# adaLN-modulated gated linear recurrence with a top-one routed expert feed-forward

A Trainium2 kernel in raw Bass, and a series of changes to it. Each change is traced through the code, then its result is given.

The kernel runs one instruction stream per engine inside `nc.Block()` and orders them by named semaphores. A software pipeline over `NC` chunks of 256 tokens from each of the two sequences normalises, projects, convolves, scans, gates and projects back; the Tensor engine's results pass through PSUM to the Scalar and Vector engines, and GpSimd does part of the elementwise work. Each chunk is then normalised into `h2`, scored against the expert centroids in `psA`, given row numbers by `places`, and scattered from the two halves of `pay` to `rows_d` by indirect DMA. When all rows are written, the Sync engine fetches `NP` pages of 128 rows into a ring of six. Each page goes through one expert's two matmuls and is scattered to the output.

## The inputs

The reference program's inputs, by name, type and shape:

~~~text
L0_attn_x: float32 [2, 2048, 128]
L0_attn_Wi: float32 [384, 128]
L0_attn_conv_w: float32 [192, 1, 4]
L0_attn_conv_b: float32 [192]
L0_attn_Wg: float32 [384, 192]
L0_attn_bg: float32 [384]
L0_attn_forget_base: float32 [192]
L0_attn_Wo: float32 [128, 192]
L0_ffn_centroids: float32 [8, 128]
L0_ffn_ln_g: float32 [8, 128]
L0_ffn_ln_b: float32 [8, 128]
L0_ffn_w1: float32 [8, 128, 512]
L0_ffn_b1: float32 [8, 512]
L0_ffn_w2: float32 [8, 512, 128]
L0_ffn_b2: float32 [8, 128]
L0_c: float32 [2, 128]
L0_wmod: float32 [128, 768]
~~~

## The kernel

This version passes the check below. Parts that the changes do not touch are left out, as marked.

~~~python
from contextlib import ExitStack
import concourse.bass as bass
from concourse import mybir
ALU = mybir.AluOpType
ACT = mybir.ActivationFunctionType
AX = mybir.AxisListType
F32 = mybir.dt.float32
BF16 = mybir.dt.bfloat16
I32 = mybir.dt.int32
U32 = mybir.dt.uint32
P = 128
EPS = 1e-5
CONV_B, BG_F, BG_I, FORGET, CONV_W, LN_G, LN_B, COND, CENT, SMALL = 0, 3, 6, 9, 12, 24, 32, 40, 42, 50
def ge(eng, sem, value):
    if isinstance(value, int) and value <= 0:
        return
    eng.wait_ge(sem, value)
def ge_apart(eng, sem, value, passed):
    ge(eng, sem, value)
    if not isinstance(value, int):
        eng.sem_inc(passed, 1)
def adaln_block_kernel(nc, x_d, WiT_d, WgT_d, WoT_d, small_d, w1_d, b1_d, w2_d, b2_d, wmod_d, out_d):
    B, T, D = x_d.shape
    HID = WgT_d.shape[0]
    E, _, F = w1_d.shape
    TC = 256
    NC = T // TC
    NJ = TC // P
    NI = B * NJ
    NT = B * T // P
    HH = HID - P
    FJ = F // P
    G = 3
    NP = NT + E - 1
    RING = 6
    HALF = RING // 2
    PAY = 2 * D + 4
    REG = B * T + P
    NM = 4 * G
    assert B == 2 and HH == 64 and D == P and T % TC == 0 and (NP - 3) % RING == 0
    ctx = ExitStack()
    with ctx:
        def sb(name, shape, dt=F32):
            return ctx.enter_context(nc.sbuf_tensor(name, shape, dt))
        def ps(name):
            return ctx.enter_context(nc.psum_tensor(name, [P, 512], F32))
        def sem(name):
            return ctx.enter_context(nc.semaphore(name))
        rows_d = nc.dram_tensor("rows_d", [E * REG + (E - 1) * P, PAY], F32, kind="Internal").ap()
# ... lines 50 to 74 left out
        gaB = sb("gaB", [P, B, D])
        sbB = sb("sbB", [P, B, D])
        cbB = sb("cbB", [P, B, D])
        gbB = sb("gbB", [P, B, D])
# ... lines 79 to 99 left out
        gh = sb("gh", [P, G, TC])
        h2 = sb("h2", [P, NI, D])
        h2T = sb("h2T", [P, NI, P])
        pay = sb("pay", [P, 2, NI, PAY])
        am = sb("am", [P, NI])
        oh = sb("oh", [P, 2, NI, E])
        em = sb("em", [P, NI])
        O = sb("O", [P, B, NC * NJ, E], BF16)
# ... lines 108 to 111 left out
        placef = sb("placef", [P, NI])
        placei = sb("placei", [P, 2, NI], U32)
        s8 = sb("s8", [P, 4, E])
        s8i = sb("s8i", [P, 2, E], I32)
# ... lines 116 to 138 left out
        s_ew, s_out = sem("experts_in"), sem("out_written")
        s_id0, s_const, s_zero, s_iota = sem("ident_zeroed"), sem("ident"), sem("zeroed"), sem("iotas")
        s_cond, s_silu, s_siluB, s_mod, s_modev = sem("cond_tanh"), sem("silu"), sem("siluB"), sem("mod_mm"), sem("mod_copied")
        s_prep, s_dexp, s_decay, s_wog, s_wgd = sem("prep"), sem("decay_exp"), sem("decay"), sem("wo_gated"), sem("wg_diag")
        s_st = [sem(f"ln{n}_stats") for n in range(3)]
        s_mv = [sem(f"ln{n}_mean_var") for n in range(3)]
        s_ve = [sem(f"ln{n}_var_eps") for n in range(3)]
        s_rs = [sem(f"ln{n}_rstd") for n in range(3)]
        s_n1, s_xt, s_hT = sem("n1"), sem("x_turned"), sem("hT")
        s_mm, s_ev = sem("proj_mm"), sem("proj_read")
        s_up, s_conv, s_a, s_sq, s_y, s_beta = sem("u_copied"), sem("conv"), sem("alpha"), sem("alpha_sq"), sem("one_less_sq"), sem("beta")
        s_v, s_xin, s_scan, s_carry, s_g = sem("gated_beta"), sem("rec_in"), sem("scan"), sem("carry"), sem("gelu_h")
        s_rank, s_place, s_dest, s_ids = sem("ranks_mm"), sem("place_steps"), sem("destinations"), sem("token_numbers")
        s_op, s_x1, s_n2, s_h2m, s_h2 = sem("wo_mm"), sem("x1"), sem("n2"), sem("h2_scaled"), sem("h2")
        s_rm, s_r, s_xn = sem("gb_h2"), sem("resid"), sem("xn")
        s_h2p, s_h2T, s_aff, s_am, s_ar = sem("h2_turned"), sem("h2T"), sem("aff_mm"), sem("aff_max"), sem("aff_read")
        s_rt, s_O, s_row = sem("route_steps"), sem("onehot"), [sem(f"rows_written{h}") for h in range(2)]
        s_dummy, s_free = sem("empty_pages_written"), sem("free_rows")
        s_tab, s_tabs = sem("table_steps"), sem("tables")
        s_passed = [sem(f"{e}_passed") for e in ("dve", "pool", "sp")]
        s_six = sem("scatter_index")
        s_gat = [sem(f"gathered{q}") for q in range(RING)]
        s_sct = [sem(f"scattered{q}") for q in range(RING)]
        s_pt, s_pxT, s_p1, s_ph, s_pht, s_phT, s_p2 = (sem("page_turned"), sem("page_xT"), sem("page_mm1"),
            sem("page_h"), sem("page_h_turned"), sem("page_hT"), sem("page_mm2"))
        s_al, s_t1 = [sem(f"page_alpha{h}") for h in range(2)], [sem(f"page_y{h}") for h in range(2)]
        s_ta, s_gs, s_t2, s_o = sem("page_tanh"), sem("page_gate"), sem("page_yg"), sem("page_out")
        def first_in(c):
            return 0 if c == 0 else NM * c - 6
        def first_gate(c):
            return first_in(c + 1) + 6 if c + 1 < NC else first_in(c) + NM
        def tm(s):
            return bass.ds(s * TC, TC)
        def table(eng, tab, k, n, top):
            return nc.values_load_multi_w_load_instructions(
                tab[0:1, bass.ds(k, n)], engines=[eng.engine], min_val=0, max_val=top,
                skip_runtime_bounds_check_because="the counts that the tables are made of add up to the tokens")[1]
        def experts(eng, k, n):
            return table(eng, eoi, k, n, E - 1)
        def bc(ap, n):
            return ap.unsqueeze(1).to_broadcast([P, n, ap.shape[-1]])
        block = ctx.enter_context(nc.Block())
        @block.sync
        def _(sp):
            sp.dma_start(small[:, :], small_d).then_inc(s_small, 16)
            sp.dma_start(wmod[:, :], wmod_d).then_inc(s_wmod, 16)
            def load_x(c):
                for b in range(B):
                    sp.dma_start(xs[:, c, b * NJ:(b + 1) * NJ, :],
                                 x_d[b, c * TC:(c + 1) * TC, :].rearrange("(j p) d -> p j d", p=P)).then_inc(s_x[c], 16)
            load_x(0)
# ... lines 190 to 199 left out
            sp.dma_start(b2B[:, :], b2_d.partition_broadcast(P)).then_inc(s_ew, 16)
            sp.wait_ge(s_iota, 2)
            for k in range(E - 1):
                sp.dma_start(rows_d[E * REG + k * P:E * REG + (k + 1) * P, :], empty[:, :]).then_inc(s_dummy, 16)
            sp.wait_ge(s_conv, 9 * NC)
            sp.dma_start(w2.rearrange("p (n d) -> p n d", d=D),
                         w2_d.rearrange("e (j p) d -> p (e j) d", p=P)).then_inc(s_ew, 16)
            sp.wait_ge(s_g, NC)
            sp.dma_start(b1B, b1_d.partition_broadcast(P)).then_inc(s_ew, 16)
            sp.wait_ge(s_free, 1)
            free = table(sp, freei, 0, E, E * REG - P)
            for e in range(E):
                sp.dma_start(rows_d[bass.ds(free[e], P), :], empty[:, :]).then_inc(s_dummy, 16)
            def fetch(k, q, row):
                sp.dma_start(pg[:, q, :], rows_d[bass.ds(row, P), :]).then_inc(s_gat[q], 16)
            sp.wait_ge(s_dummy, 16 * (2 * E - 1))
            for h in range(2):
                sp.wait_ge(s_row[h], 16 * NT // 2)
            sp.wait_ge(s_tabs, 2)
            starts = table(sp, rowi, 0, RING, E * REG + (E - 2) * P)
            for k in range(RING):
                fetch(k, k, starts[k])
            with sp.Fori(1, NP // RING) as lap:
                starts = table(sp, rowi, lap * RING, RING, E * REG + (E - 2) * P)
                for q in range(RING):
                    ge_apart(sp, s_o, lap * RING - RING + q + 1, s_passed[2])
                    ge_apart(sp, s_six, lap * RING - RING + q + 1, s_passed[2])
                    fetch(lap * RING + q, q, starts[q])
            first = NP // RING * RING
            starts = table(sp, rowi, first, NP % RING, E * REG + (E - 2) * P)
            for k in range(first, NP):
                sp.wait_ge(s_o, k - RING + 1)
# ... lines 232 to 234 left out
        def _(pe):
# ... lines 236 to 243 left out
            def turn_x(c):
                for b in range(B):
                    ge(pe, s_h2T, 2 * (c - 5) + b + 1)
                    ge(pe, s_n1, NI * c + NJ * (b + 1))
                    for j in range(NJ):
                        mm = pe.transpose(psT[b][:, j * P:(j + 1) * P], n1[:, b * NJ + j, :], ident[:, :])
                    mm.then_inc(s_xt, 1)
            def project(n, parts):
                ge(pe, s_ev, n - G + 1)
                for out, lhsT, rhs, start, stop in parts:
                    mm = pe.matmul(out, lhsT, rhs, start=start, stop=stop, skip_group_check=True)
                mm.then_inc(s_mm, 1)
            def project_in(c):
                ge(pe, s_hT, 2 * c + 2)
                first = first_in(c)
                for k in range(6):
                    ch = HID * (1 - k // 3)
                    ring = psM[k % G]
                    g = k % 3
                    if g < 2:
                        project(first + k % 6, [(ring[:, 0:TC], WiT[:, ch:ch + P], hT[:, g, :], True, True)])
                    else:
                        project(first + k % 6, [(ring[b * HH:(b + 1) * HH, 0:TC], WiT[:, ch + P:ch + HID], hT[:, b, :], True, True)
                                       for b in range(B)])
            def project_gates(c):
                ge(pe, s_conv, 9 * c + 9)
                first = first_gate(c)
                for k in range(6, 12):
                    o = HID * ((k - 6) // 3)
                    ring = psM[k % G]
                    g = k % 3
                    if g < 2:
                        half = slice(g * HH, (g + 1) * HH)
                        project(first + k % 6, [(ring[:, 0:TC], WgA[:, o:o + P], uc[:, c % 3, g, :], True, False),
                                       (ring[:, 0:TC], WgH[half, o:o + P], uc[half, c % 3, 2, :], False, True)])
                    else:
                        project(first + k % 6, [(ring[:, 0:TC], WgD[:, (k - 6) // 3, :], uc[:, c % 3, 2, :], True, False)]
                                + [(ring[b * HH:(b + 1) * HH, 0:TC], WgA[:, o + P:o + HID], uc[:, c % 3, b, :], False, True)
                                   for b in range(B)])
            def project_out(c):
                ge(pe, s_g, c + 1)
                ge(pe, s_x1, 2 * c)
                for b in range(B):
                    half = slice(b * HH, (b + 1) * HH)
                    for j in range(NJ):
                        out = psO[b][:, j * D:(j + 1) * D]
                        pe.matmul(out, gh[:, b, j * P:(j + 1) * P], WoAg[:, b, :], start=True, stop=False)
                        mm = pe.matmul(out, gh[half, 2, j * P:(j + 1) * P], WoHg[half, :], start=False, stop=True)
                    mm.then_inc(s_op, 1)
            def turn_h2(c):
                for b in range(B):
                    ge(pe, s_h2, 2 * c + b + 1)
                    ge(pe, s_hT, 2 * min(c + 4, NC - 1) + b + 1)
                    for j in range(NJ):
                        mm = pe.transpose(psT[b][:, j * P:(j + 1) * P], h2[:, b * NJ + j, :], ident[:, :])
                    mm.then_inc(s_h2p, 1)
            def affinities(c):
                ge(pe, s_ar, c)
                ge(pe, s_place, 4 * (c - 1) + 2)
                for b in range(B):
                    ge(pe, s_h2T, 2 * c + b + 1)
                    for j in range(NJ):
                        i = b * NJ + j
                        mm = pe.matmul(psA[:, i * E:(i + 1) * E], h2T[:, i, :], small[:, CENT:CENT + E],
                                       start=True, stop=True)
                mm.then_inc(s_aff, 1)
            def ranks(c):
                ge(pe, s_O, 2 * c + 2)
                ge(pe, s_place, 4 * c)
                ge(pe, s_ar, c + 1)
                onehot = lambda i: O[:, i // NJ, c * NJ + i % NJ, :]
                for i in range(NI + 1):
                    out = psA[:, (NI + i) * E:(NI + i + 1) * E]
                    for n in range(i):
                        mm = pe.matmul(out, ones[:, :], onehot(n), start=(n == 0), stop=(n == NI - 1))
                    if i < NI:
                        mm = pe.matmul(out, below[:, :], onehot(i), start=(i == 0), stop=True)
                mm.then_inc(s_rank, 1)
            pe.wait_ge(s_const, 1)
            for s in range(-2, NC + 3):
                if 0 <= s + 1 < NC:
                    if s < 0:
                        pe.wait_ge(s_wi, 16)
                    project_in(s + 1)
                if s >= 3:
                    if s == 3:
                        pe.wait_ge(s_iota, 2)
                    ranks(s - 3)
                if 0 <= s < NC:
                    if s == 0:
                        pe.wait_ge(s_wg, 48)
                        pe.wait_ge(s_wgd, 4)
                    project_gates(s)
                if 0 <= s - 1 < NC:
                    if s == 1:
                        pe.wait_ge(s_wog, 3)
                    project_out(s - 1)
                if s + 2 < NC:
                    turn_x(s + 2)
                if 0 <= s - 2 < NC:
                    turn_h2(s - 2)
                    affinities(s - 2)
            def turn_page(k, q, lap):
                pe.wait_ge(s_gat[q], 16 * (lap + 1))
                ge(pe, s_pxT, k)
                pe.transpose(psT[0][:, 0:P], pg[:, q, 0:D], ident[:, :]).then_inc(s_pt, 1)
            def up_page(k, e):
                pe.wait_ge(s_pxT, k + 1)
                ge(pe, s_ph, k)
                pe.matmul(psH[:, :], xT, w1[:, bass.ds(e * F, F)], start=True, stop=True).then_inc(s_p1, 1)
            def turn_h(k):
                pe.wait_ge(s_ph, k + 1)
                ge(pe, s_phT, k)
                for j in range(FJ):
                    mm = pe.transpose(psHT[:, j * P:(j + 1) * P], hs[:, j * P:(j + 1) * P], ident[:, :])
                mm.then_inc(s_pht, 1)
            def down_page(k, q, lap, e):
                pe.wait_ge(s_phT, k + 1)
                ge(pe, s_t1[q % 2], HALF * lap + q // 2)
                for j in range(FJ):
                    mm = pe.matmul(psY[q % 2][:, 0:D], hTs[:, j * P:(j + 1) * P], w2[:, bass.ds(e * F + j * D, D)],
                                   start=(j == 0), stop=(j == FJ - 1))
                mm.then_inc(s_p2, 1)
# ... lines 367 to 372 left out
            def page(k, q, lap, es):
                turn_h(k)
                if not isinstance(k, int) or k + 1 < NP:
                    up_page(k + 1, es[q + 1])
                if not isinstance(k, int) or k + 2 < NP:
                    turn_page(k + 2, (q + 2) % RING, lap + (q + 2) // RING)
                down_page(k, q, lap, es[q])
# ... lines 380 to 389 left out
        def _(act):
# ... lines 391 to 394 left out
            def scale_hT(c):
                for b in range(B):
                    ge(act, s_xt, 2 * c + b + 1)
                    if c:
                        ge(act, s_mm, first_in(c - 1) + 6)
                    act.activation(hT[:, b, :], psT[b][:, 0:TC], ACT.Identity, bias=modT[:, b:b + 1],
                                   scale=modT[:, 2 + b:3 + b]).then_inc(s_hT, 1)
# ... lines 402 to 413 left out
            def read_gates(c):
                for k in range(6, 12):
                    g = k % 3
                    ge(act, s_mm, first_gate(c) + k - 5)
                    if k == 9:
                        ge(act, s_v, c)
                    act.activation((tf if k < 9 else ti)[:, g, :], psM[k % G][:, 0:TC], ACT.Tanh,
                                   bias=bgh[:, k - 6:k - 5], scale=0.5).then_inc(s_ev, 1)
            def alpha(c):
                ge(act, s_scan, 3 * c)
                for g in range(G):
                    ge(act, s_ev, first_gate(c) + 1 + g)
                    act.activation(av[:, g, :], tf[:, g, :], ACT.Exp, bias=decay[:, 4, g:g + 1],
                                   scale=decay[:, 4, g:g + 1]).then_inc(s_a, 1)
                ge(act, s_a, 3 * c + 3)
                act.activation(tf[:, :, :], av[:, :, :], ACT.Square).then_inc(s_sq, 1)
            def beta(c):
                ge(act, s_y, c + 1)
                act.activation(bt[:, :, :], bt[:, :, :], ACT.Sqrt, bias=epsc[:, :]).then_inc(s_beta, 1)
            def copy_h2T(c):
                for b in range(B):
                    ge(act, s_h2p, 2 * c + b + 1)
                    ge(act, s_aff, c)
                    act.activation(h2T[:, b * NJ:(b + 1) * NJ, :].rearrange("p j t -> p (j t)"), psT[b][:, 0:TC],
                                   ACT.Copy).then_inc(s_h2T, 1)
            for s in range(-2, NC + 2):
                if 0 <= s + 1 < NC:
                    if s < 0:
                        act.wait_ge(s_zero, 1)
                    read_in(s + 1)
                if 0 <= s < NC:
                    if s == 0:
                        act.wait_ge(s_prep, 5)
                    read_gates(s)
                    if s == 0:
                        act.wait_ge(s_decay, 8)
                        act.wait_ge(s_iota, 1)
                    alpha(s)
                if s + 2 < NC:
                    if s < -1:
                        act.wait_ge(s_modev, 2)
                    scale_hT(s + 2)
                if s >= 2:
                    copy_h2T(s - 2)
                if 0 <= s < NC:
                    beta(s)
            def scale_page(k, e):
                act.wait_ge(s_pt, k + 1)
                ge(act, s_p1, k)
                act.activation(xT, psT[0][:, 0:P], ACT.Identity, bias=small[:, bass.ds(LN_B + e, 1)],
                               scale=small[:, bass.ds(LN_G + e, 1)]).then_inc(s_pxT, 1)
            def page(k, q, lap, es):
                act.wait_ge(s_pht, k + 1)
                ge(act, s_p2, k)
                act.activation(hTs, psHT[:, :], ACT.Relu).then_inc(s_phT, 1)
                if not isinstance(k, int) or k + 2 < NP:
                    scale_page(k + 2, es[q + 2])
                act.wait_ge(s_gat[q], 16 * (lap + 1))
                ge(act, s_al[q % 2], HALF * lap + q // 2)
                act.activation(ta[:, q % 2:q % 2 + 1], pg[:, q, 2 * D:2 * D + 1], ACT.Tanh, scale=0.5).then_inc(s_ta, 1)
# ... lines 474 to 487 left out
        def _(dve):
            v = dve
            steps = [0]
            def prep(ins):
                ins.then_inc(s_prep, 1)
                steps[0] += 1
                v.wait_ge(s_prep, steps[0])
            v.wait_ge(s_small, 16)
            prep(v.tensor_scalar(decay[:, 0, :], small[:, FORGET:FORGET + G], -1.0, None, ALU.mult))
            prep(v.tensor_tensor(decay[:, 3, :], small[:, FORGET:FORGET + G], decay[:, 0, :], ALU.max))
            prep(v.tensor_scalar(decay[:, 0, :], decay[:, 3, :], -1.0, None, ALU.mult))
            prep(v.tensor_scalar(bgh[:, :], small[:, BG_F:BG_F + 2 * G], 0.5, None, ALU.mult))
            prep(v.tensor_scalar(decay[:, 3, :], small[:, FORGET:FORGET + G], 0.0, -4.0, ALU.max, ALU.mult))
            v.wait_ge(s_cond, 1)
            v.scalar_tensor_tensor(out=silu[:, :], in0=silu[:, :], scalar=1.0, in1=small[:, COND:COND + B],
                                   op0=ALU.add, op1=ALU.mult).then_inc(s_silu, 1)
            v.wait_ge(s_silu, 1)
            v.tensor_scalar(silu[:, :], silu[:, :], 0.5, None, ALU.mult).then_inc(s_silu, 1)
            v.wait_ge(s_silu, 2)
            v.wait_ge(s_iota, 1)
            for b in range(B):
                v.tensor_scalar(siluB[:, b, :], zeros[:, :], 0.0, silu[:, b:b + 1], ALU.mult,
                                ALU.add).then_inc(s_siluB, 1)
            v.wait_ge(s_mod, 1)
            v.tensor_copy(modT[:, 0:2], psA[:, 0:2]).then_inc(s_modev, 1)
            v.tensor_scalar(modT[:, 2:4], psA[:, 2:4], 1.0, None, ALU.add).then_inc(s_modev, 1)
            def ln_stats(n, c, tile):
                for i in range(NI):
                    v.bn_stats(st[:, n, i, :], tile(i)).then_inc(s_st[n], 1)
                ge_apart(v, s_st[n], NI * c + NI, s_passed[0])
                for i in range(NI):
                    v.bn_aggr(mv[:, n, i, :], st[:, n, i, :]).then_inc(s_mv[n], 1)
            def ln_out(n, c, tile, out, done):
                ge(v, s_rs[n], c + 1)
                for i in range(NI):
                    v.tensor_scalar(out(i), tile(i), mv[:, n, i, 0:1], rs[:, n, i:i + 1], ALU.subtract,
                                    ALU.mult).then_inc(done, 1)
            def conv(c):
                ge(v, s_ev, first_in(c) + 3)
                ge(v, s_up, 3 * c + 3)
                for n in range(1, 4):
                    for g in range(G):
                        ge(v, s_conv, 9 * c + 3 * n + g - 5)
                        w = CONV_W + 3 * (3 - n) + g
                        v.scalar_tensor_tensor(out=uc[:, c % 3, g, :], in0=up[:, g, bass.ds(c * TC + 3 - n, TC)],
                                               scalar=small[:, w:w + 1], in1=uc[:, c % 3, g, :], op0=ALU.mult,
                                               op1=ALU.add).then_inc(s_conv, 1)
            def residual(c):
                for b in range(B):
                    ge(v, s_op, 2 * c + b + 1)
                    xb = xs[:, c, b * NJ:(b + 1) * NJ, :].rearrange("p j d -> p (j d)")
                    v.tensor_tensor(xb, xb, psO[b][:, 0:NJ * D], ALU.add).then_inc(s_x1, 1)
                v.wait_ge(s_x1, 2 * c + 2)
            def modulated(c):
                ge(v, s_h2p, 2 * c)
                ge(v, s_rm, 2 * c)
                ln_out(1, c, lambda i: xs[:, c, i, :], lambda i: h2[:, i, :], s_n2)
            def shift(c):
                for b in range(B):
                    ge(v, s_h2m, 2 * c + b + 1)
                    hb = h2[:, b * NJ:(b + 1) * NJ, :]
                    v.tensor_tensor(hb, hb, bc(sbB[:, b, :], NJ), ALU.add).then_inc(s_h2, 1)
                v.wait_ge(s_h2, 2 * c + 2)
            def rows(c):
                ge(v, s_row[c % 2], 16 * NI * (c // 2))
                ln_out(2, c, lambda i: h2[:, i, :], lambda i: pay[:, c % 2, i, 0:D], s_xn)
                for b in range(B):
                    ge(v, s_rm, 2 * c + b + 1)
                    rb = pay[:, c % 2, b * NJ:(b + 1) * NJ, D:2 * D]
                    v.tensor_tensor(rb, rb, xs[:, c, b * NJ:(b + 1) * NJ, :], ALU.add).then_inc(s_r, 1)
            def gate_input(c):
                ge(v, s_beta, c + 1)
                v.scalar_tensor_tensor(out=vx[:, :, :], in0=ti[:, :, :], scalar=1.0, in1=bt[:, :, :],
                                       op0=ALU.add, op1=ALU.mult).then_inc(s_v, 1)
            def recur(c):
                ge(v, s_xin, c + 1)
                ge(v, s_g, c)
                for g in range(G):
                    if isinstance(c, int) and c == 0:
                        first = 0.0
                    else:
                        first = hc[:, g:g + 1]
                        if g == 0:
                            ge(v, s_carry, c)
                    v.tensor_tensor_scan(hh[:, g, :], av[:, g, :], vx[:, g, :], first, ALU.mult,
                                         ALU.add).then_inc(s_scan, 1)
                ge(v, s_scan, 3 * c + 3)
                v.tensor_copy(hc[:, :], hh[:, :, TC - 1]).then_inc(s_carry, 1)
            def route(c):
                ge(v, s_aff, c + 1)
                aff = psA[:, 0:NI * E].rearrange("p (i e) -> p i e", e=E)
                v.tensor_reduce(am[:, :], aff, AX.X, ALU.max).then_inc(s_am, 1)
                ge(v, s_am, c + 1)
                v.tensor_copy(pay[:, c % 2, :, 2 * D], am[:, :]).then_inc(s_rt, 1)
                v.tensor_tensor(oh[:, 0, :, :], aff, am[:, :].unsqueeze(2).to_broadcast([P, NI, E]),
                                ALU.is_equal).then_inc(s_ar, 1)
                ge(v, s_ar, c + 1)
                v.tensor_tensor(oh[:, 1, :, :], oh[:, 0, :, :], bc(iotaE[:, :], NI), ALU.mult).then_inc(s_rt, 1)
                ge(v, s_rt, 3 * c + 2)
                v.tensor_reduce(em[:, :], oh[:, 1, :, :], AX.X, ALU.min).then_inc(s_rt, 1)
                ge(v, s_rt, 3 * c + 3)
                for b in range(B):
                    v.tensor_tensor(O[:, b, bass.ds(c * NJ, NJ), :], bc(iotaE[:, :], NJ),
                                    em[:, b * NJ:(b + 1) * NJ].unsqueeze(2).to_broadcast([P, NJ, E]),
                                    ALU.is_equal).then_inc(s_O, 1)
            def gates_of_modulation():
                for b in range(B):
                    v.wait_ge(s_mod, 2 + b)
                    prep(v.tensor_copy(gaB[:, b, :], psO[b][:, 0:D]))
                    prep(v.tensor_copy(sbB[:, b, :], psO[b][:, D:2 * D]))
                    prep(v.tensor_scalar(cbB[:, b, :], psO[b][:, 2 * D:3 * D], 1.0, None, ALU.add))
                    v.tensor_copy(gbB[:, b, :], psO[b][:, 3 * D:4 * D]).then_inc(s_modev, 1)
                v.wait_ge(s_modev, 2 + B)
                for gate in (gaB, gbB):
                    prep(v.tensor_scalar(mtmp[:, 0, :, :], gate[:, :, :], -1.0, None, ALU.mult))
                    prep(v.tensor_tensor(mtmp[:, 0, :, :], mtmp[:, 0, :, :], gate[:, :, :], ALU.max))
                    prep(v.tensor_scalar(mtmp[:, 0, :, :], mtmp[:, 0, :, :], 0.25, None, ALU.max))
                    prep(v.tensor_scalar(mtmp[:, 1, :, :], gate[:, :, :], 0.0, 2.0, ALU.is_ge, ALU.mult))
                    prep(v.scalar_tensor_tensor(out=gate[:, :, :], in0=mtmp[:, 1, :, :], scalar=-1.0,
                                                in1=mtmp[:, 0, :, :], op0=ALU.add, op1=ALU.mult))
                prep(v.tensor_tensor(gbdiff[:, :], gbB[:, 1, :], gbB[:, 0, :], ALU.subtract))
                v.wait_ge(s_wo, 48)
                v.scalar_tensor_tensor(out=WoAg[:, :, :], in0=gaB[:, :, :], scalar=0.5, in1=bc(WoA[:, :], B),
                                       op0=ALU.mult, op1=ALU.mult).then_inc(s_wog, 1)
                for b in range(B):
# ... lines 613 to 615 left out
            def decays():
                v.wait_ge(s_wg, 48)
                v.wait_ge(s_zero, 1)
                for n in range(2):
                    o = HID * n + P
                    for b in range(B):
                        half = slice(b * HH, (b + 1) * HH)
                        v.tensor_copy(WgD[half, n, half], WgH[half, o:o + HH]).then_inc(s_wgd, 1)
                v.wait_ge(s_dexp, 1)
                z, s, s2, acc = decay[:, 1, :], decay[:, 0, :], decay[:, 2, :], decay[:, 4, :]
                prep(v.tensor_scalar(s2, z, 2.0, None, ALU.add))
                prep(v.reciprocal(s2, s2))
                prep(v.tensor_tensor(s, z, s2, ALU.mult))
                prep(v.tensor_tensor(s2, s, s, ALU.mult))
                prep(v.tensor_scalar(acc, s2, 1.0 / 17, 1.0 / 15, ALU.mult, ALU.add))
                done = 0
                for n in (13, 11, 9, 7, 5, 3, 1):
                    v.tensor_tensor(acc, acc, s2, ALU.mult).then_inc(s_decay, 1)
                    done += 1
                    v.wait_ge(s_decay, done)
                    prep(v.tensor_scalar(acc, acc, 1.0 / n, None, ALU.add))
                prep(v.tensor_tensor(acc, acc, s, ALU.mult))
                v.scalar_tensor_tensor(out=acc, in0=acc, scalar=-8.0, in1=decay[:, 3, :], op0=ALU.mult,
                                       op1=ALU.add).then_inc(s_decay, 1)
            def places(c):
                ge(v, s_rank, c + 1)
                by_e = lambda a: a.rearrange("p (i e) -> p i e", e=E)
                v.tensor_tensor(by_e(place[:, :]), by_e(psA[:, NI * E:2 * NI * E]), bc(base[:, :], NI),
                                ALU.add).then_inc(s_place, 1)
                v.wait_ge(s_place, 4 * c + 1)
                v.tensor_tensor(base[:, :], base[:, :], psA[:, 2 * NI * E:(2 * NI + 1) * E], ALU.add).then_inc(s_place, 1)
                by_t = place[:, :].rearrange("p (b j e) -> p b j e", b=B, e=E)
                v.tensor_tensor(by_t, by_t, O[:, :, bass.ds(c * NJ, NJ), :], ALU.mult).then_inc(s_place, 1)
                v.wait_ge(s_place, 4 * c + 3)
                v.tensor_reduce(placef[:, :], by_e(place[:, :]), AX.X, ALU.add).then_inc(s_place, 1)
                v.wait_ge(s_place, 4 * c + 4)
                ge(v, s_row[c % 2], 16 * NI * (c // 2))
                v.tensor_copy(placei[:, c % 2, :], placef[:, :]).then_inc(s_dest, 1)
            for s in range(-2, NC + 3):
                ahead = lambda i: xs[:, s + 2, i, :]
                if 0 <= s - 1 < NC:
                    gate_input(s - 1)
                if 0 <= s - 2 < NC:
                    modulated(s - 2)
                if s + 2 < NC:
                    v.wait_ge(s_x[s + 2], 32)
                    ln_stats(0, s + 2, ahead)
                if 0 <= s + 1 < NC:
                    conv(s + 1)
                if s >= 3:
                    if s == 3:
                        v.wait_ge(s_iota, 2)
                    places(s - 3)
                if 0 <= s - 1 < NC:
                    recur(s - 1)
                if 0 <= s - 2 < NC:
                    shift(s - 2)
                    ln_stats(2, s - 2, lambda i: h2[:, i, :])
                if s + 2 < NC:
                    ge(v, s_xt, 2 * (s + 2))
                    ln_out(0, s + 2, ahead, lambda i: n1[:, i, :], s_n1)
                if 0 <= s - 1 < NC:
                    residual(s - 1)
                    ln_stats(1, s - 1, lambda i: xs[:, s - 1, i, :])
                if 0 <= s - 2 < NC:
                    rows(s - 2)
                    route(s - 2)
                if s == -2:
                    decays()
                if s == 0:
                    gates_of_modulation()
            tb = [0]
            def tab(ins):
                ins.then_inc(s_tab, 1)
                tb[0] += 1
                v.wait_ge(s_tab, tb[0])
            v.tensor_copy(freei[:, :], base[:, :]).then_inc(s_free, 1)
            pages, pend, wide = (s8[:, n, :] for n in range(3))
            tab(v.tensor_scalar(s8i[:, 0, :], base[:, :], float(P - 1), None, ALU.add))
            tab(v.tensor_scalar(s8i[:, 1, :], s8i[:, 0, :], 7, None, ALU.logical_shift_right))
            tab(v.tensor_copy(pages, s8i[:, 1, :]))
            tab(v.scalar_tensor_tensor(out=pages, in0=iotaE[:, :], scalar=-float(REG // P), in1=pages, op0=ALU.mult,
                                       op1=ALU.add))
            tab(v.tensor_scalar(pages, pages, -float(E * (REG // P)), None, ALU.add))
            tab(v.tensor_tensor_scan(pend, onesf[:, :], pages, 0.0, ALU.mult, ALU.add))
            tab(v.tensor_tensor(ends[:, :, :], iotaP[:, :].unsqueeze(2).to_broadcast([P, NP, E]),
                                pend.unsqueeze(1).to_broadcast([P, NP, E]), ALU.is_ge))
            tab(v.tensor_reduce(eof[:, 0, :], ends[:, :, :], AX.X, ALU.add))
            v.tensor_scalar(eoi[:, :], eof[:, 0, :], float(E - 1), None, ALU.min).then_inc(s_tabs, 1)
            tab(v.tensor_scalar(wide, pages, -float(P), float(REG), ALU.mult, ALU.add))
            tab(v.tensor_tensor(endw[:, :, :], ends[:, :, :], wide.unsqueeze(1).to_broadcast([P, NP, E]), ALU.mult))
# ... lines 707 to 709 left out
            def bias_h(k, e):
                v.wait_ge(s_p1, k + 1)
                ge(v, s_pht, k)
                v.tensor_tensor(hs, psH[:, :], b1B[:, bass.ds(e * F, F)], ALU.add).then_inc(s_ph, 1)
# ... lines 714 to 747 left out
        def _(pool):
# ... lines 749 to 755 left out
            g.memset(epsc[:, :], 1e-6)
            g.memset(mhalf[:, :], -0.5).then_inc(s_iota, 1)
            g.wait_ge(s_id0, 1)
            g.affine_select(out=ident[:, :], in_=ident[:, :], compare_op=ALU.not_equal, fill=1.0, base=0,
                            pattern=[[-1, P]], channel_multiplier=1).then_inc(s_const, 1)
            def rstd(n, c):
                ge_apart(g, s_mv[n], NI * c + NI, s_passed[1])
                g.tensor_scalar(ve[:, n, :], mv[:, n, :, 1], EPS, None, ALU.add).then_inc(s_ve[n], 1)
                ge(g, s_ve[n], c + 1)
                g.tensor_tensor(rs[:, n, :], ve[:, n, :], mhalf[:, :], ALU.pow).then_inc(s_rs[n], 1)
            def modulate(c):
                for b in range(B):
                    ge(g, s_n2, NI * c + NJ * (b + 1))
                    hb = h2[:, b * NJ:(b + 1) * NJ, :]
                    g.tensor_tensor(hb, hb, bc(cbB[:, b, :], NJ), ALU.mult).then_inc(s_h2m, 1)
            def gate_h2(c):
                ge(g, s_row[c % 2], 16 * NI * (c // 2))
                rstd(2, c)
                for b in range(B):
                    ge(g, s_h2, 2 * c + b + 1)
                    g.tensor_tensor(pay[:, c % 2, b * NJ:(b + 1) * NJ, D:2 * D], h2[:, b * NJ:(b + 1) * NJ, :],
                                    bc(gbB[:, b, :], NJ), ALU.mult).then_inc(s_rm, 1)
                    g.iota(pay[:, c % 2, b * NJ:(b + 1) * NJ, 2 * D + 1], pattern=[[P, NJ]], base=b * T + c * TC,
                           channel_multiplier=1, allow_small_or_imprecise_dtypes=True).then_inc(s_ids, 1)
            def dispatch(c, tiles):
                ge(g, s_ids, 2 * c + 2)
                ge(g, s_xn, NI * c + NI)
                ge(g, s_r, 2 * c + 2)
                ge(g, s_rt, 3 * c + 1)
                ge(g, s_dest, c + 1)
                for i in tiles:
                    g.indirect_dma_start(out=rows_d, out_offset=bass.IndirectOffsetOnAxis(
                        ap=placei[:, c % 2, i:i + 1], axis=0), in_=pay[:, c % 2, i, :], in_offset=None).then_inc(s_row[c % 2], 16)
            def one_less_square(c):
                ge(g, s_sq, c + 1)
                ge(g, s_v, c)
                g.tensor_scalar(bt[:, :, :], tf[:, :, :], -1.0, 1.0, ALU.mult, ALU.add).then_inc(s_y, 1)
            def rec_input(c):
                ge(g, s_v, c + 1)
                g.tensor_tensor(vx[:, :, :], vx[:, :, :], uc[:, c % 3, :, :], ALU.mult).then_inc(s_xin, 1)
            def gated(c):
                ge(g, s_scan, 3 * c + 3)
                ge(g, s_op, 2 * c)
                g.tensor_tensor(gh[:, :, :], gg[:, :, tm(c)], hh[:, :, :], ALU.mult).then_inc(s_g, 1)
            rstd(0, 0)
            g.wait_ge(s_zero, 1)
            g.affine_select(out=below[:, :], in_=below[:, :], compare_op=ALU.is_gt, fill=0.0, base=0,
                            pattern=[[1, P]], channel_multiplier=-1)
            g.memset(pay[:, :, :, 2 * D + 3], 0.0)
            for b in range(B):
                g.memset(pay[:, :, b * NJ:(b + 1) * NJ, 2 * D + 2], float(b))
            g.memset(empty[:, 0:2 * D + 1], 0.0)
            g.memset(empty[:, 2 * D + 2:PAY], 0.0)
            g.memset(empty[:, 2 * D + 1:2 * D + 2], float(2 * B * T))
            g.iota(iotaE[:, :], pattern=[[1, E]], base=-E, channel_multiplier=0, allow_small_or_imprecise_dtypes=True)
            g.iota(iotaP[:, :], pattern=[[1, NP]], base=0, channel_multiplier=0, allow_small_or_imprecise_dtypes=True)
            g.iota(base[:, :], pattern=[[REG, E]], base=0, channel_multiplier=0, allow_small_or_imprecise_dtypes=True)
            g.memset(onesf[:, :], 1.0).then_inc(s_iota, 1)
            for s in range(-1, NC + 3):
                if 0 <= s - 1 < NC:
                    rec_input(s - 1)
                if 0 <= s - 2 < NC:
                    modulate(s - 2)
                if s + 2 < NC:
                    rstd(0, s + 2)
                if s >= 3:
                    dispatch(s - 3, range(0, NI // 2))
                if 0 <= s - 1 < NC:
                    gated(s - 1)
                if s >= 3:
                    dispatch(s - 3, range(NI // 2, NI))
                if 0 <= s < NC:
                    one_less_square(s)
                if 0 <= s - 2 < NC:
                    gate_h2(s - 2)
                if 0 <= s - 1 < NC:
                    rstd(1, s - 1)
            def scatter(k, q, lap):
                ge_apart(g, s_gat[q], 16 * (lap + 1), s_passed[1])
                ge_apart(g, s_sct[q], 16 * lap, s_passed[1])
                g.tensor_copy(six[:, q:q + 1], pg[:, q, 2 * D + 1:2 * D + 2]).then_inc(s_six, 1)
                g.wait_ge(s_six, k + 1)
                ge_apart(g, s_o, k + 1, s_passed[1])
                g.indirect_dma_start(out=out_d, out_offset=bass.IndirectOffsetOnAxis(ap=six[:, q:q + 1], axis=0),
                                     in_=og[:, q, :], in_offset=None, bounds_check=B * T - 1,
                                     oob_is_err=False).then_inc(s_sct[q], 16)
            for k in range(RING):
# ... lines 843 to 850 left out
def kernel(**inputs):
# ... lines 852 to 855 left out
    def groups(v):
        return _np.stack([v[:P], v[:P], _np.concatenate([v[P:], v[P:]])], axis=1)
    H = a["L0_attn_Wg"].shape[1]
    bg = a["L0_attn_bg"]
    cw = a["L0_attn_conv_w"][:, 0, :]
    small = _np.concatenate(
        [groups(a["L0_attn_conv_b"]), groups(bg[:H]), groups(bg[H:]), groups(a["L0_attn_forget_base"])]
        + [groups(cw[:, k]) for k in range(cw.shape[1])]
        + [a["L0_ffn_ln_g"].T, a["L0_ffn_ln_b"].T, a["L0_c"].T, a["L0_ffn_centroids"].T], axis=1)
    arrays = {
        "x": a["L0_attn_x"], "WiT": a["L0_attn_Wi"].T, "WgT": a["L0_attn_Wg"].T, "WoT": a["L0_attn_Wo"].T,
# ... lines 867 to 871 left out
    args = [nc.dram_tensor(n, v.shape, mybir.dt.from_np(v.dtype), kind="ExternalInput").ap() for n, v in arrays.items()]
    shape = a["L0_attn_x"].shape
    out = nc.dram_tensor("out", (shape[0] * shape[1], shape[2]), F32, kind="ExternalOutput").ap()
# ... lines 875 to 878 left out
~~~

## The check

Each version is built for the chip and then run in the instruction-level simulator with its race detector on. The run must end, and the outputs must be finite and agree with the reference within bounds. A version can fail by a data race (a PSUM bank conflict among them), a semaphore race, a deadlock, NaN or inf, wrong values, a read of memory that it has not written, or a refusal by the build. The simulator fills memory that was never written with NaN and refuses most reads of bytes that still belong to an earlier tile.

## Change 1, to the kernel above

~~~diff
--- before.py
+++ after.py
@@ -542,12 +542,6 @@
                 ge(v, s_h2p, 2 * c)
                 ge(v, s_rm, 2 * c)
                 ln_out(1, c, lambda i: xs[:, c, i, :], lambda i: h2[:, i, :], s_n2)
-            def shift(c):
-                for b in range(B):
-                    ge(v, s_h2m, 2 * c + b + 1)
-                    hb = h2[:, b * NJ:(b + 1) * NJ, :]
-                    v.tensor_tensor(hb, hb, bc(sbB[:, b, :], NJ), ALU.add).then_inc(s_h2, 1)
-                v.wait_ge(s_h2, 2 * c + 2)
             def rows(c):
                 ge(v, s_row[c % 2], 16 * NI * (c // 2))
                 ln_out(2, c, lambda i: h2[:, i, :], lambda i: pay[:, c % 2, i, 0:D], s_xn)
@@ -669,16 +663,17 @@
                 if 0 <= s - 1 < NC:
                     recur(s - 1)
                 if 0 <= s - 2 < NC:
-                    shift(s - 2)
+                    ge(v, s_h2, 2 * (s - 2) + 2)
                     ln_stats(2, s - 2, lambda i: h2[:, i, :])
                 if s + 2 < NC:
                     ge(v, s_xt, 2 * (s + 2))
                     ln_out(0, s + 2, ahead, lambda i: n1[:, i, :], s_n1)
+                if 0 <= s - 2 < NC:
+                    rows(s - 2)
                 if 0 <= s - 1 < NC:
                     residual(s - 1)
                     ln_stats(1, s - 1, lambda i: xs[:, s - 1, i, :])
                 if 0 <= s - 2 < NC:
-                    rows(s - 2)
                     route(s - 2)
                 if s == -2:
                     decays()
@@ -768,6 +763,11 @@
                     ge(g, s_n2, NI * c + NJ * (b + 1))
                     hb = h2[:, b * NJ:(b + 1) * NJ, :]
                     g.tensor_tensor(hb, hb, bc(cbB[:, b, :], NJ), ALU.mult).then_inc(s_h2m, 1)
+            def shift(c):
+                for b in range(B):
+                    ge(g, s_h2m, 2 * c + b + 1)
+                    hb = h2[:, b * NJ:(b + 1) * NJ, :]
+                    g.tensor_tensor(hb, hb, bc(sbB[:, b, :], NJ), ALU.add).then_inc(s_h2, 1)
             def gate_h2(c):
                 ge(g, s_row[c % 2], 16 * NI * (c // 2))
                 rstd(2, c)
@@ -816,6 +816,7 @@
                     rec_input(s - 1)
                 if 0 <= s - 2 < NC:
                     modulate(s - 2)
+                    shift(s - 2)
                 if s + 2 < NC:
                     rstd(0, s + 2)
                 if s >= 3:
~~~

The change moves `shift` from the Vector block to the GpSimd block, straight after `modulate`, and runs `rows` ahead of `residual` and its `ln_stats`. Two things are to be checked: whether every access to `h2` and `sbB` around the moved add is ordered by a semaphore, and whether the `s_rm` waits in `rows` can be met without any later Vector instruction.

`modulated` writes `h2` and increments `s_n2`. `modulate` waits for that, and `shift`, now on GpSimd too, waits for `s_h2m` at `2 * c + b + 1` before its in-place add. Two increments of `s_h2` per chunk remain. `turn_h2` and `gate_h2` wait for `2 * c + b + 1`, and `ln_stats(2, ...)` stands behind `ge(v, s_h2, 2 * (s - 2) + 2)`. The next `modulated` waits for `s_h2p` and `s_rm`; the Vector engine's own reads lie in a strict FIFO ahead of `route`'s waits. `sbB` is written at `s == 0` under `prep`, which waits for each copy, two steps before the first `s_n2`. Every access is ordered.

In GpSimd step `s`, `gate_h2(s - 2)` follows calls that need `gate_input`, `modulated`, `ln_stats(0, s + 2)`, `places` and `recur`, all ahead of `rows` on the Vector queue. `one_less_square(s)` needs `alpha(s)`, which rests on `recur(s - 1)`. `rstd(2, s - 2)` needs `ln_stats(2, ...)`, also ahead, and the `s_row` count comes from scatters issued a step earlier. `residual` supplies none of these, so `s_rm` reaches `2 * c + 2`.

Verdict: it passes the check.

Result: the version passed the check.

## Change 2, to the kernel above

~~~diff
--- before.py
+++ after.py
@@ -326,14 +326,16 @@
                         pe.wait_ge(s_wi, 16)
                     project_in(s + 1)
                 if s >= 3:
-                    if s == 3:
-                        pe.wait_ge(s_iota, 2)
-                    ranks(s - 3)
+                    affinities(s - 3)
                 if 0 <= s < NC:
                     if s == 0:
                         pe.wait_ge(s_wg, 48)
                         pe.wait_ge(s_wgd, 4)
                     project_gates(s)
+                if s >= 3:
+                    if s == 3:
+                        pe.wait_ge(s_iota, 2)
+                    ranks(s - 3)
                 if 0 <= s - 1 < NC:
                     if s == 1:
                         pe.wait_ge(s_wog, 3)
@@ -342,7 +344,6 @@
                     turn_x(s + 2)
                 if 0 <= s - 2 < NC:
                     turn_h2(s - 2)
-                    affinities(s - 2)
             def turn_page(k, q, lap):
                 pe.wait_ge(s_gat[q], 16 * (lap + 1))
                 ge(pe, s_pxT, k)
@@ -541,6 +542,7 @@
             def modulated(c):
                 ge(v, s_h2p, 2 * c)
                 ge(v, s_rm, 2 * c)
+                ge(v, s_xn, NI * c)
                 ln_out(1, c, lambda i: xs[:, c, i, :], lambda i: h2[:, i, :], s_n2)
             def shift(c):
                 for b in range(B):
@@ -665,7 +667,7 @@
                 if s >= 3:
                     if s == 3:
                         v.wait_ge(s_iota, 2)
-                    places(s - 3)
+                    route(s - 3)
                 if 0 <= s - 1 < NC:
                     recur(s - 1)
                 if 0 <= s - 2 < NC:
@@ -677,9 +679,10 @@
                 if 0 <= s - 1 < NC:
                     residual(s - 1)
                     ln_stats(1, s - 1, lambda i: xs[:, s - 1, i, :])
+                if s >= 3:
+                    places(s - 3)
                 if 0 <= s - 2 < NC:
                     rows(s - 2)
-                    route(s - 2)
                 if s == -2:
                     decays()
                 if s == 0:
@@ -811,19 +814,19 @@
             g.iota(iotaP[:, :], pattern=[[1, NP]], base=0, channel_multiplier=0, allow_small_or_imprecise_dtypes=True)
             g.iota(base[:, :], pattern=[[REG, E]], base=0, channel_multiplier=0, allow_small_or_imprecise_dtypes=True)
             g.memset(onesf[:, :], 1.0).then_inc(s_iota, 1)
-            for s in range(-1, NC + 3):
+            for s in range(-1, NC + 4):
                 if 0 <= s - 1 < NC:
                     rec_input(s - 1)
                 if 0 <= s - 2 < NC:
                     modulate(s - 2)
                 if s + 2 < NC:
                     rstd(0, s + 2)
-                if s >= 3:
-                    dispatch(s - 3, range(0, NI // 2))
+                if s >= 4:
+                    dispatch(s - 4, range(0, NI // 2))
                 if 0 <= s - 1 < NC:
                     gated(s - 1)
-                if s >= 3:
-                    dispatch(s - 3, range(NI // 2, NI))
+                if s >= 4:
+                    dispatch(s - 4, range(NI // 2, NI))
                 if 0 <= s < NC:
                     one_less_square(s)
                 if 0 <= s - 2 < NC:
~~~

The change runs `affinities`, `route` and `dispatch` one step later, moves `ranks` behind `project_gates` and `places` behind `residual`, lengthens the GpSimd loop, and adds an `s_xn` wait to `modulated`. Two things are to be checked: whether reads and writes of `psA` by `affinities`, `ranks`, `route` and `places` stay ordered, and whether the `s_row` waits in `rows`, `places` and `gate_h2` can be met in the new order.

`affinities(c)` and `ranks(c)` still alternate on the Tensor queue, now both in step `c + 3`. `affinities(c)` waits for `s_ar` at `c`, which follows the last `psA` read of `route(c - 1)`, and for `s_place` at `4 * (c - 1) + 2`, which follows both `psA` reads of `places(c - 1)`. `ranks(c)` waits for `s_ar` at `c + 1`. In return `route` waits for `s_aff` and `places` for `s_rank`, each at `c + 1`. Writes and reads of `psA` stay apart.

`dispatch(s - 4)` needs `route` and `places` of its chunk, both in Vector step `s - 1`. Between its halves `gated(s - 1)` needs `recur(s - 1)`, which precedes `rows` and follows `route(s - 3)`; the waits of `affinities(s - 3)` all lie in step `s - 1`. `rows(s - 2)` and `gate_h2(s - 2)` need chunk `s - 4`, scattered earlier in that GpSimd step, and `places(s - 3)` needs chunk `s - 5`. `range(-1, NC + 4)` dispatches chunks 0 to `NC - 1`. `s_xn` at `NI * c` holds `modulated` until `rows(c - 1)` has read `h2`. All `s_row` waits can be met.

Verdict: it passes the check.

Result: the version passed the check.

## Change 3, on top of change 2

~~~diff
--- before.py
+++ after.py
@@ -454,10 +454,10 @@
                     if s < -1:
                         act.wait_ge(s_modev, 2)
                     scale_hT(s + 2)
+                if 0 <= s < NC:
+                    beta(s)
                 if s >= 2:
                     copy_h2T(s - 2)
-                if 0 <= s < NC:
-                    beta(s)
             def scale_page(k, e):
                 act.wait_ge(s_pt, k + 1)
                 ge(act, s_p1, k)
@@ -814,7 +814,7 @@
             g.iota(iotaP[:, :], pattern=[[1, NP]], base=0, channel_multiplier=0, allow_small_or_imprecise_dtypes=True)
             g.iota(base[:, :], pattern=[[REG, E]], base=0, channel_multiplier=0, allow_small_or_imprecise_dtypes=True)
             g.memset(onesf[:, :], 1.0).then_inc(s_iota, 1)
-            for s in range(-1, NC + 4):
+            for s in range(-1, NC + 3):
                 if 0 <= s - 1 < NC:
                     rec_input(s - 1)
                 if 0 <= s - 2 < NC:
~~~

The change puts `beta` ahead of `copy_h2T` on the Scalar engine and ends the GpSimd loop at `NC + 3` where it ended at `NC + 4`. Two things are to be checked: whether the `s_y` wait in `beta` can be met before `copy_h2T` has run, and whether `dispatch` is issued for every chunk, so that both `s_row` semaphores reach `16 * NT // 2`.

`beta(s)` waits for `s_y` at `s + 1`, from `one_less_square(s)`. That needs `alpha(s)`, ahead of `beta(s)` on the Scalar queue, and `gate_input(s - 1)`. Before it on GpSimd, `gated(s - 1)` needs `recur(s - 1)`, which follows `route(s - 3)`; this rests on `affinities(s - 3)` and so on `copy_h2T(s - 3)`, a Scalar step earlier. Nothing here needs `copy_h2T(s - 2)`, so the `s_y` wait can be met.

`dispatch(s - 4)` runs for `s >= 4`, and `range(-1, NC + 3)` ends at `s = NC + 2`, so chunks 0 to `NC - 2` are sent. Each adds 64 to `s_row[c % 2]`. The Sync engine waits for `16 * NT // 2` on each; as `NT` is `4 * NC`, that is `32 * NC`, the count of `NC / 2` chunks, which both halves reach only for an even `NC`. Chunk `NC - 1` is therefore odd, and `s_row[1]` stops 64 short.

The Sync engine parks ahead of every `fetch`, so `s_gat[0]` stays 0. `turn_page` and `scatter` wait for it, `scale_page` for `s_pt`, `bias_h` for `s_p1`. No queued instruction adds the missing 64.

Verdict: it deadlocks.

Result: the version deadlocked.

~~~text
DeadlockException: Deadlock detected!
simulate(): machine quiescent with 8 timeline(s) still parked — deadlock:
  The program has branches, so an instruction said to be still to come may never run.
  Core 0: SP is stuck at I-152 (EventSemaphore, just before kernel.py:173): rows_written1 (Sem177) is 192 and must be >= 256. Everything found on this core that adds to it has run; PL I-4484 (DMACopy, kernel.py:790) is the last in program order.
  Core 0: PE is stuck at I-1011 (Matmult, kernel.py:350): gathered0 (Sem186) is 0 and must be >= 16. SP I-170 (DMACopy, kernel.py:214) would add 16, but comes 3 instructions after I-152, where SP is stuck; 2 more instructions would add to it.
[cut]
~~~
